# Group-normalised multi-head self-attention block with output projection and residual

A Trainium2 kernel in raw Bass, and a series of changes to it. Each change is traced through the code, then its result is given.

The kernel runs 64 iterations of one head pair each. Step `x` attends with one head over eight key-tile slots while the next head is prepared in the three `fill` PSUM banks. The tensor engine issues logits, value products and numbered `fill` units. The scalar engine computes exponentials and the high parts of split operands, and the vector and gpsimd engines compute the low parts, row maxima, sums and normalisation. Each `fill` unit raises `fill_ready` when written and `fill_free` when consumed, so a unit can reuse a bank only after the unit three places earlier has been freed. Further semaphores order the probability tiles, the weight and input loads, and the single `xs` buffer that prepares the next batch.

## The inputs

The reference program's inputs, by name, type and shape:

~~~text
x: float32 [16, 512, 32, 32]
L0_conv_gn_scale: float32 [512]
L0_conv_gn_bias: float32 [512]
L0_conv_w_qkv: float32 [1536, 512]
L0_conv_b_qkv: float32 [1536]
L0_conv_w_proj: float32 [512, 512]
L0_conv_b_proj: float32 [512]
~~~

## The kernel

This version passes the check below. Parts that the changes do not touch are left out, as marked.

~~~python
from contextlib import ExitStack
import concourse.bass as bass
from concourse import mybir
F32 = mybir.dt.float32
F32R = mybir.dt.float32r
F16 = mybir.dt.float16
ALU = mybir.AluOpType
ACT = mybir.ActivationFunctionType
AX = mybir.AxisListType
B, C, T = 16, 512, 1024
HEADS, DH = 8, 64
GROUPS, EPS = 32, 1e-5
P = 128
KT = C // P
PAIRS = HEADS // 2
ITERS = B * PAIRS
NS = T // P
HALF = 512
QK_SCALE = float(DH) ** -0.25
XN_MAX = 128.0
V_RANGE = 32768.0
P_SHIFT = 4 * 0.6931471805599453
VW = 2 * DH + 2
OT_BANK = 3
PL_ON_DVE = (7,)
MAX_EARLY = [(tt, 0) for tt in range(NS // 2)]
MAX_ORDER = MAX_EARLY + [(tt, u) for tt in range(NS) for u in (0, 1) if (tt, u) not in MAX_EARLY]
def slots_of(i_static, x, tail, prep, xprep):
    y = 1 - x
    row_maxima = iter([("max", y, tt, u) for tt, u in MAX_ORDER] if prep else [])
    def maxima(n):
        return [u for _, u in zip(range(n), row_maxima)]
    if x == 0:
        slots = [
            [("mean",)] * xprep + [("qk", y, 0)],
            [("qk", y, 1)] + [("var",)] * xprep + maxima(2),
            maxima(3),
            maxima(2) + [("ot", 0)] * tail + maxima(1),
            maxima(2) + [("ot", 1)] * tail + maxima(1),
            maxima(3) + [("proj", 0)] * tail,
            maxima(2) + [("proj", 1)] * tail,
            [("m", y)] + [("proj", 2)] * tail + [("vt", 1)] + [("proj", 3)] * tail,
        ]
    else:
        slots = [
            [("qk", y, 0)] * prep + [("proj", 4)] * tail,
            [("qk", y, 1)] * prep + [("proj", 5)] * tail,
            [("proj", 6)] * tail + maxima(2),
            maxima(2) + [("v", 0)] * prep + maxima(1),
            maxima(2) + [("v", 1)] * prep + maxima(1),
            maxima(4) + [("vt", 0)] * prep,
            maxima(4) + [("proj", 7)] * tail,
            [("m", y)] * prep,
        ]
    return slots
class Part:
    def __init__(self, base, first, last, tail, prep, xprep, steps=(0, 1)):
        self.base, self.first, self.last = base, first, last
        self.tail, self.prep, self.xprep, self.steps = tail, prep, xprep, steps
# ... lines 60 to 71 left out
    def number(self, i, u, x):
        return self.base + (i - self.first) * self.per + self.index[u, x]
    def start(self, i):
        return self.base + (i - self.first) * self.per
    def bank(self, u, x):
        return (self.base + self.index[u, x]) % 3
def parts_after(base):
    parts = []
    def add(first, last, **k):
        parts.append(Part(parts[-1].end if parts else base, first, last, **k))
    add(-1, -1, tail=False, prep=True, xprep=False, steps=(1,))
# ... lines 83 to 88 left out
def attention_block(nc, x_in, gn_scale, gn_bias, w_qkv, b_qkv, w_proj, b_proj,
                    ident_in, group_in, mask_in, out, w_dram):
    ctx = ExitStack()
    def sb(name, shape, dt=F32):
        return ctx.enter_context(nc.sbuf_tensor(name, shape, dt))
    def sem(name):
        return ctx.enter_context(nc.semaphore(name))
    with ctx:
# ... lines 97 to 140 left out
        logits = ctx.enter_context(nc.psum_tensor("logits", [P, T], F32))
        o_ps = ctx.enter_context(nc.psum_tensor("o_ps", [P, 3 * HALF], F32))
        fill = [ctx.enter_context(nc.psum_tensor(f"fill{k}", [P, HALF], F32)) for k in range(3)]
# ... lines 144 to 155 left out
        wp_in = sem("wp_in")
        xs_in = sem("xs_in")
        acc_in = sem("acc_in")
        acc_out = sem("acc_out")
        dup_q = [sem(f"dup_q{x}") for x in range(2)]
        logits_ready = sem("logits_ready")
        pv_done = sem("pv_done")
        exp_done = sem("exp_done")
        ph_done = sem("ph_done")
        pl_dve = sem("pl_dve")
        pl_pool = sem("pl_pool")
        qk_hi = sem("qk_hi")
        k_copied = sem("k_copied")
        q_lo = sem("q_lo")
        vt_hi = sem("vt_hi")
        at_hi = sem("at_hi")
        o_low_done = sem("o_low_done")
        r_done = sem("r_done")
        o_sum_done = sem("o_sum_done")
        o_n_done = sem("o_n_done")
        neg_done = sem("neg_done")
        bn_done = sem("bn_done")
# ... lines 178 to 180 left out
        xn_hi = sem("xn_hi")
        xn_lo = sem("xn_lo")
        raw = [p_f[:, k * HALF:(k + 1) * HALF] for k in range(2)]
        gamma = p_f[:, 2 * HALF:3 * HALF]
# ... lines 185 to 190 left out
        NQK, NV, NP = HEADS, PAIRS, KT
        NW = NQK + NV + NP
        def w_rows(n):
            if n < NQK:
                r = n * 3 * DH
                return [(w_qkv[r:r + P, :], b_qkv[r:r + P], 0, P)]
            if n < NQK + NV:
                return [(w_qkv[r:r + DH, :], b_qkv[r:r + DH], x * DH, DH)
                        for x in range(2) for r in [(2 * (n - NQK) + x) * 3 * DH + 2 * DH]]
            r = (n - NQK - NV) * P
            return [(w_proj[r:r + P, :], b_proj[r:r + P], 0, P)]
        def w_loads(n):
            return len(w_rows(n))
# ... lines 204 to 214 left out
        def for_parts(eng, body):
            for part in parts:
                if part.first == part.last:
                    body(part, part.first)
                else:
                    with eng.Fori(part.first, part.last + 1) as i:
                        body(part, i)
        def wait(eng, s, value):
            if isinstance(value, int) and value <= 0:
                return
            eng.wait_ge(s, value)
        def o_tile(tt, a, b):
            at = (tt // OT_BANK) * HALF + (tt % OT_BANK) * VW
            return o_ps[:, at + a:at + b]
        def o_tiles(a, b):
            return o_ps[:, :].rearrange("p (g w) -> p g w", g=3)[:, :, 0:OT_BANK * VW] \
                .rearrange("p g (t w) -> p g t w", t=OT_BANK)[:, :, :, a:b]
        def nine(t):
            return t[:, :].rearrange("p (g t d) -> p g t d", g=3, t=OT_BANK)
        def v_cols(x, a, b):
            return v_t[x][:, :].rearrange("p (s w) -> p s w", s=NS)[:, :, a:b]
        def xn_at(t, batch, j, a, n):
            return t[:, bass.ds((batch % 2) * (KT * T) + j * T + a, n)]
        def wait_low(eng, n, s):
            k, s4 = (n, s - 4) if s >= 4 else (n - 1, s + 4)
            on_dve = s4 in PL_ON_DVE
            same = [t for t in range(NS) if (t in PL_ON_DVE) == on_dve]
            count = k * len(same) + same.index(s4) + 1
            wait(eng, pl_dve if on_dve else pl_pool, count)
        def wait_low_of(eng, n, s):
            on_dve = s in PL_ON_DVE
            same = [t for t in range(NS) if (t in PL_ON_DVE) == on_dve]
            eng.wait_ge(pl_dve if on_dve else pl_pool, n * len(same) + same.index(s) + 1)
        def wait_apart(eng, s, value):
            if isinstance(value, int):
                return wait(eng, s, value)
            value = eng.to_reg(value)
            eng.wait_ge(const_set, 6 + CONST_DVE)
            eng.wait_ge(s, value)
        block = ctx.enter_context(nc.Block())
        @block.sync
        def _(eng):
# ... lines 257 to 265 left out
            for n in range(NW):
# ... lines 267 to 270 left out
                if n == 3:
                    for o in range(KT):
                        eng.dma_start(acc[:, o * T:(o + 1) * T], x_in[0, o * P:(o + 1) * P, :])\
                            .then_inc(acc_in, 16)
                    eng.dma_start(xs[:, :], x_in[0, 0:P, :]).then_inc(xs_in, 16)
            for j in range(1, KT):
                eng.wait_ge(xn_lo, j)
                eng.dma_start(xs[:, :], x_in[0, j * P:(j + 1) * P, :]).then_inc(xs_in, 16)
            for k in range(2):
                eng.wait_ge(w_stored[k], 16 * NW)
            eng.dma_start(w_qk[0][:, :].bitcast(F32), w_dram[0, :, 0, :]).then_inc(wqk_in[0], 16)
            eng.dma_start(w_v[:, :].bitcast(F32), w_dram[0, :, 2, :]).then_inc(wv_in, 16)
            def loads(part, i, closes=False, more_x=True):
                if i_max(part) < ITERS - 1:
                    wait(eng, qk_hi, 4 * (2 * i + 1) + 4)
                    eng.dma_start(w_qk[1][:, :].bitcast(F32), w_dram[(i + 1) % PAIRS, :, 1, :]).then_inc(wqk_in[1], 16)
                if more_x:
                    wait(eng, xn_lo, KT + i + 1)
                    k = i + 1
                    eng.dma_start(xs[:, :], x_in[k // PAIRS + 1, bass.ds((k % PAIRS) * P, P), :])\
                        .then_inc(xs_in, 16)
                if i_max(part) < ITERS - 2:
                    wait(eng, qk_hi, 4 * (2 * i + 2) + 4)
                    eng.dma_start(w_qk[0][:, :].bitcast(F32), w_dram[(i + 2) % PAIRS, :, 0, :]).then_inc(wqk_in[0], 16)
                    wait(eng, vt_hi, 2 * (i + 1) + 1)
                    eng.dma_start(w_v[:, :].bitcast(F32), w_dram[(i + 2) % PAIRS, :, 2, :]).then_inc(wv_in, 16)
                if part.first >= 0:
                    if part.tail:
                        wait(eng, fill_ready, part.number(i, ("proj", 2 * KT - 1), 1) + 1)
                    eng.dma_start(w_p[:, :].bitcast(F32), w_dram[i % PAIRS, :, 3, :]).then_inc(wp_in, 16)
                if closes:
                    finish_batch(part, i)
            def i_max(part):
                return part.last
            def finish_batch(part, i):
                b = i // PAIRS
                for o in range(KT):
                    u = ("proj", 2 * o + 1)
                    eng.wait_ge(fill_free, part.number(i, u, 0 if o < 2 else 1) + 1)
                    eng.dma_start(out[b - 1, o * P:(o + 1) * P, :], acc[:, o * T:(o + 1) * T])\
                        .then_inc(acc_out, 16)
                for o in range(KT):
                    eng.wait_ge(acc_out, 16 * KT * b)
                    eng.dma_start(acc[:, o * T:(o + 1) * T], x_in[b, o * P:(o + 1) * P, :])\
                        .then_inc(acc_in, 16)
            main = parts[2]
# ... lines 317 to 334 left out
        def _(eng):
# ... lines 336 to 340 left out
            eng.memset(p_bias[:, :], 0.0).then_inc(const_set, 1)
            def inverse_std(n, number):
                eng.wait_ge(fill_free, number + 1)
                wait(eng, y_done, n)
                eng.tensor_tensor(rstd[:, :], var_eps[:, :], minus_half[:, :], ALU.pow)\
                    .then_inc(rstd_done, 1)
            def norm_tile(n, batch, j):
                eng.wait_ge(xn_hi, n + 1)
                eng.tensor_tensor(xn_at(xn_l, batch, j, 0, T), xs[:, :],
                                  xn_at(xn_h, batch, j, 0, T).bitcast(F32), ALU.subtract)\
                    .then_inc(xn_lo, 1)
            eng.wait_ge(const_set, 6 + CONST_DVE)
            for j in range(KT):
                inverse_std(j, number_of["var", j])
                norm_tile(j, 0, j)
            def low_parts(i, x, s):
                g = (2 * i + x) * NS + s
                eng.wait_ge(ph_done, g + 1)
                wait(eng, pv_done, g - 3)
                r = (s % 4) * T
                eng.tensor_tensor(p_l[:, r:r + T], p_f[:, r:r + T], p_h[:, r:r + T], ALU.subtract)\
                    .then_inc(pl_pool, 1)
            def body(part, i):
                if part.first < 0:
                    return
                for x in range(2):
                    for s in range(NS):
                        if x == 0 and s == 1 and part.xprep:
                            inverse_std(i + KT, part.number(i, ("var",), 0))
                        if s not in PL_ON_DVE:
                            low_parts(i, x, s)
                        if x == 0 and s == 4 and part.xprep:
                            norm_tile(i + KT, i // PAIRS + 1, i % PAIRS)
            for_parts(eng, body)
        @block.scalar
        def _(eng):
            eng.wait_ge(const_set, 6 + CONST_DVE)
            for n in range(NW):
                u = number_of["wt", n]
                eng.wait_ge(fill_ready, u + 1)
                if n >= 2:
                    eng.wait_ge(w_stored[n % 2], 32 * (n // 2))
                ps = fill[u % 3]
                if n < NQK:
                    eng.activation(st_h[n % 2], ps[:, :], ACT.Copy, scale=QK_SCALE).then_inc(wt_hi, 1)
                elif n < NQK + NV:
                    eng.activation(st_h[n % 2], ps[:, :], ACT.Copy).then_inc(wt_hi, 1)
                else:
                    o = n - NQK - NV
                    if o == 0:
                        eng.wait_ge(w_steps, W_STEPS)
                    if o >= 1:
                        eng.wait_ge(fill_ready, number_of["pb", o - 1] + 1)
                    eng.activation(wt_f, ps[:, :], ACT.Copy).then_inc(wt_raw, 1)
                    for k in range(KT):
                        a = eng.activation(st_h[n % 2][:, k * P:(k + 1) * P], ps[:, k * P:(k + 1) * P],
                                           ACT.Copy, scale=v_inv[:, k:k + 1])
                    a.then_inc(wt_hi, 1)
                wait(eng, wt_hi, n + 1)
                wait(eng, fill_free, u + 1)
                for part, st in enumerate((st_h, st_l)):
                    if n < NQK:
# ... lines 403 to 412 left out
            def norm_tile(n, batch, j):
                wait_apart(eng, y_done, n + 1)
                eng.activation(xn_at(xn_h, batch, j, 0, T), xs[:, :], ACT.Copy).then_inc(xn_hi, 1)
            for j in range(KT):
                norm_tile(j, 0, j)
            def body(part, i):
                att = part.first >= 0
                for x in part.steps:
                    y = 1 - x
                    n = 2 * i + x
                    def high_parts(n, s):
                        g, r = n * NS + s, (s % 4) * T
                        eng.wait_ge(exp_done, g + 1)
                        wait(eng, pv_done, g - 3)
                        eng.activation(p_h[:, r:r + T], p_f[:, r:r + T], ACT.Copy).then_inc(ph_done, 1)
                    def second_k(half):
                        c = half * HALF
                        eng.wait_ge(qk_hi, 4 * (n + 1) + 2 * half + 2)
                        eng.activation(a_k[y][0:DH, c:c + HALF], a_k[y][DH:P, c:c + HALF].bitcast(F32),
                                       ACT.Copy).then_inc(k_copied, 1)
                    def of_unit(u):
                        ps = fill[part.bank(u, x)]
                        if u[0] in ("qk", "vt", "ot"):
                            wait_apart(eng, fill_ready, part.number(i, u, x) + 1)
                        if u[0] == "qk":
                            h, c = u[1], u[2] * HALF
                            head = (n + 1) % HEADS
                            for dst, to in ((a_q[h], 0), (a_k[h], DH)):
                                eng.activation(dst[to:to + DH, c:c + HALF], ps[to:to + DH, :],
                                               ACT.Identity,
                                               bias=qk_bias[to:to + DH, bass.ds(head, 1)])\
                                    .then_inc(qk_hi, 1)
                        elif u[0] == "vt":
                            eng.activation(v_cols(u[1], 0, DH),
                                           ps[:, :].rearrange("p (s d) -> p s d", s=NS), ACT.Copy)\
                                .then_inc(vt_hi, 1)
                        elif u[0] == "ot":
                            c = u[1] * HALF
                            eng.activation(at_h[:, c:c + HALF], ps[:, :], ACT.Copy).then_inc(at_hi, 1)
                    for s in range(NS):
                        units = part.slots[x][s]
                        if s == 1 and ("qk", y, 1) in units:
                            of_unit(("qk", y, 1))
                        if att:
                            g = n * NS + s
                            r = (s % 4) * T
                            eng.wait_ge(logits_ready, g + 1)
                            wait(eng, exp_done, g - 3)
                            wait(eng, ph_done, g - 3)
                            wait_low(eng, n, s)
                            eng.activation(p_f[:, r:r + T], logits[:, :], ACT.Exp, bias=p_shift[:, :])\
                                .then_inc(exp_done, 1)
                        if s == 1 and (att and not (x == 0 and part.first == 0)):
                            eng.wait_ge(pv_done, n * NS)
                            wait(eng, o_sum_done, n - 1)
                            eng.wait_ge(r_done, n)
                            eng.activation(nine(o_low), o_tiles(DH + 1, 2 * DH + 1), ACT.Copy)\
                                .then_inc(o_low_done, 1)
                        for u in units:
                            if u[0] in ("vt", "ot"):
                                of_unit(u)
                        if s == 1 and ("qk", y, 1) in units:
                            second_k(1)
                        if att:
                            high_parts(n, s)
                        if s == 2 and ("qk", y, 1) in part.slots[x][1]:
                            eng.wait_ge(qk_hi, 4 * (n + 1) + 4)
                            eng.dma_start(b_q[y][0:DH, :].bitcast(F32), a_q[y][0:DH, :].bitcast(F32))\
                                .then_inc(dup_q[y], 16)
                        if s == 0 and ("qk", y, 0) in units:
                            of_unit(("qk", y, 0))
                            second_k(0)
                        if x == 0 and s == 3 and part.xprep:
                            norm_tile(i + KT, i // PAIRS + 1, i % PAIRS)
            for_parts(eng, body)
            last = 2 * ITERS
            eng.wait_ge(pv_done, last * NS)
            eng.wait_ge(o_sum_done, last - 1)
            eng.wait_ge(r_done, last)
            eng.activation(nine(o_low), o_tiles(DH + 1, 2 * DH + 1), ACT.Copy).then_inc(o_low_done, 1)
            for h in range(2):
                u = epilogue + h
                eng.wait_ge(fill_ready, u + 1)
                eng.activation(at_h[:, h * HALF:(h + 1) * HALF], fill[u % 3][:, :], ACT.Copy)\
                    .then_inc(at_hi, 1)
        @block.vector
        def _(eng):
# ... lines 500 to 507 left out
            def step(a):
                nonlocal count
                count += 1
                a.then_inc(w_steps, 1)
                eng.wait_ge(w_steps, count)
# ... lines 513 to 562 left out
            def stats(n):
                eng.wait_ge(xs_in, 16 * (n + 1))
                for h in range(2):
                    a = eng.bn_stats(bn[:, 6 * h:6 * h + 6], xs[:, h * HALF:(h + 1) * HALF])
                a.then_inc(bn_done, 1)
                wait_apart(eng, bn_done, 2 * n + 1)
                eng.bn_aggr(mv[:, :], bn[:, :]).then_inc(bn_done, 1)
            def mean_unit(n, number, bank):
                eng.wait_ge(fill_ready, number + 1)
                eng.tensor_copy(g_mean[:, :], fill[bank][:, 0:1]).then_inc(fill_free, 1)
                eng.wait_ge(fill_free, number + 1)
                eng.tensor_tensor(dev[:, :], mv[:, 0:1], g_mean[:, :], ALU.subtract).then_inc(x_steps, 1)
                eng.wait_ge(x_steps, 3 * n + 1)
                eng.tensor_tensor(var_in[:, :], dev[:, :], dev[:, :], ALU.mult).then_inc(x_steps, 1)
                eng.wait_ge(x_steps, 3 * n + 2)
                eng.tensor_tensor(var_in[:, :], var_in[:, :], mv[:, 1:2], ALU.add).then_inc(x_steps, 1)
            def var_unit(n, number, bank):
                eng.wait_ge(fill_ready, number + 1)
                eng.tensor_scalar(var_eps[:, :], fill[bank][:, 0:1], EPS, None, ALU.add)\
                    .then_inc(fill_free, 1)
            def normalise(n):
                eng.wait_ge(rstd_done, n + 1)
                eng.tensor_scalar(xs[:, :], xs[:, :], g_mean[:, 0:1], rstd[:, 0:1],
                                  ALU.subtract, ALU.mult).then_inc(y_done, 1)
            for j in range(KT):
                stats(j)
                mean_unit(j, number_of["mean", j], number_of["mean", j] % 3)
                var_unit(j, number_of["var", j], number_of["var", j] % 3)
                normalise(j)
            def low_parts(n, s):
                g = n * NS + s
                eng.wait_ge(ph_done, g + 1)
                wait(eng, pv_done, g - 3)
                r = (s % 4) * T
                eng.tensor_tensor(p_l[:, r:r + T], p_f[:, r:r + T], p_h[:, r:r + T], ALU.subtract)\
                    .then_inc(pl_dve, 1)
            def row_sums(n):
                eng.wait_ge(pv_done, (n + 1) * NS)
                wait(eng, o_n_done, n)
                eng.reciprocal(r_sum[:, :].rearrange("p (g t a) -> p g t a", g=3, a=1),
                               o_tiles(DH, DH + 1)).then_inc(r_done, 1)
            def output(n):
                eng.wait_ge(o_low_done, n + 1)
                eng.tensor_tensor(nine(o_sum), o_tiles(0, DH), nine(o_low), ALU.add)\
                    .then_inc(o_sum_done, 1)
            def normed(n, x):
                eng.wait_ge(o_sum_done, n + 1)
                eng.wait_ge(r_done, n + 1)
                dst = o_n[:, :].rearrange("p (t c) -> p t c", t=NS)[:, :, x * DH:(x + 1) * DH]
                src = o_sum[:, 0:NS * DH].rearrange("p (t d) -> p t d", t=NS)
                rs = r_sum[:, 0:NS].rearrange("p (t a) -> p t a", a=1).to_broadcast([P, NS, DH])
                eng.tensor_tensor(dst, src, rs, ALU.mult).then_inc(o_n_done, 1)
            def attention_sum(u, number, bank, part, i, b):
# ... lines 616 to 621 left out
                eng.scalar_tensor_tensor(acc[:, c:c + HALF], fill[bank][:, :],
                                         p_bias[:, bass.ds(p * KT + o, 1)], acc[:, c:c + HALF],
                                         ALU.add, ALU.add).then_inc(fill_free, 1)
            def unit(part, i, x, u):
                n = 2 * i + x
                number, bank = part.number(i, u, x), part.bank(u, x)
                ps = fill[bank]
                if u[0] == "qk":
                    h, half = u[1], u[2]
                    c = half * HALF
                    head = (n + 1) % HEADS
                    eng.wait_ge(qk_hi, 4 * (n + 1) + 2 * half + 1)
                    eng.scalar_tensor_tensor(a_q[h][DH:P, c:c + HALF], ps[0:DH, :],
                                             qk_bias[0:DH, bass.ds(head, 1)],
                                             a_q[h][0:DH, c:c + HALF].bitcast(F32), ALU.add, ALU.subtract)\
                        .then_inc(q_lo, 1)
                    eng.wait_ge(qk_hi, 4 * (n + 1) + 2 * half + 2)
                    eng.scalar_tensor_tensor(b_k[h][0:DH, c:c + HALF], ps[DH:P, :],
                                             qk_bias[DH:P, bass.ds(head, 1)],
                                             a_k[h][DH:P, c:c + HALF].bitcast(F32), ALU.add, ALU.subtract)\
                        .then_inc(fill_free, 1)
                elif u[0] == "max":
                    _, h, tt, half = u
                    eng.wait_ge(fill_ready, number + 1)
                    if (tt, half) == MAX_ORDER[0]:
                        wait(eng, neg_done, n + 1)
                    eng.tensor_reduce(row_max[:, 2 * tt + half:2 * tt + half + 1], ps[:, :], AX.X, ALU.max)\
                        .then_inc(fill_free, 1)
                    if (tt, half) == MAX_ORDER[-1]:
                        eng.wait_ge(fill_free, number + 1)
                        eng.tensor_reduce(neg_max[:, :], row_max[:, :].rearrange("p (t h) -> p t h", h=2),
                                          AX.X, ALU.max, negate=True).then_inc(neg_done, 1)
                elif u[0] == "m":
                    h = u[1]
                    eng.wait_ge(fill_ready, number + 1)
                    src = ps[0:NS, 0:P].rearrange("j (a c) -> j a c", a=1).to_broadcast([NS, NS, P])
                    eng.tensor_tensor(b_q[h][DH:DH + NS, :].rearrange("j (a c) -> j a c", a=NS), src,
                                      own_tile[:, :].rearrange("j (a c) -> j a c", a=NS), ALU.mult)\
                        .then_inc(fill_free, 1)
                elif u[0] == "v":
                    eng.wait_ge(fill_ready, number + 1)
                    eng.tensor_copy(v_f[:, u[1] * HALF:(u[1] + 1) * HALF], ps[:, :]).then_inc(fill_free, 1)
                elif u[0] == "vt":
                    h = u[1]
                    eng.wait_ge(vt_hi, n + 2 if x == 0 else n + 2)
                    eng.tensor_tensor(v_cols(h, DH + 1, 2 * DH + 1),
                                      ps[:, :].rearrange("p (s d) -> p s d", s=NS),
                                      v_cols(h, 0, DH), ALU.subtract).then_inc(fill_free, 1)
                elif u[0] == "ot":
                    c = u[1] * HALF
                    eng.wait_ge(at_hi, 2 * (i - 1) + u[1] + 1)
                    eng.tensor_tensor(at_l[:, c:c + HALF], ps[:, :], at_h[:, c:c + HALF].bitcast(F32),
                                      ALU.subtract).then_inc(fill_free, 1)
                elif u[0] == "proj":
                    attention_sum(u, number, bank, part, i, (i - 1) // PAIRS)
                elif u[0] == "mean":
                    mean_unit(i + KT, number, bank)
                elif u[0] == "var":
                    var_unit(i + KT, number, bank)
            def body(part, i):
                att = part.first >= 0
                for x in part.steps:
                    n = 2 * i + x
                    for s in range(NS):
                        prev = NS - 1 if s == 0 else s - 1
                        first_step = part.first == 0 and x == 0
                        if x == 0 and s == 0 and part.xprep:
                            stats(i + KT)
                        if att and prev in PL_ON_DVE and not (s == 0 and first_step):
                            low_parts(n - 1 if s == 0 else n, prev)
                        units = part.slots[x][s]
                        if s == 1 and ("qk", 1 - x, 1) in units:
                            unit(part, i, x, units[0])
                            units = units[1:]
                        if units[:1] == [("var",)]:
                            unit(part, i, x, units[0])
                            units = units[1:]
                        if s == 1 and att and not first_step:
                            row_sums(n - 1)
                            if units:
                                unit(part, i, x, units[0])
                                units = units[1:]
                            output(n - 1)
                        for u in units:
                            unit(part, i, x, u)
                        if s == 1 and att and not first_step:
                            normed(n - 1, 1 - x)
                        if x == 0 and s == 2 and part.xprep:
                            normalise(i + KT)
            for_parts(eng, body)
            last = 2 * ITERS
            if NS - 1 in PL_ON_DVE:
                low_parts(last - 1, NS - 1)
            row_sums(last - 1)
            output(last - 1)
            normed(last - 1, 1)
            for h in range(2):
                u = epilogue + h
                c = h * HALF
                eng.wait_ge(at_hi, 2 * (ITERS - 1) + h + 1)
                eng.tensor_tensor(at_l[:, c:c + HALF], fill[u % 3][:, :], at_h[:, c:c + HALF].bitcast(F32),
                                  ALU.subtract).then_inc(fill_free, 1)
            for k in range(2 * KT):
                u = epilogue + 2 + k
                attention_sum(("proj", k), u, u % 3, None, ITERS, B - 1)
        @block.tensor
        def _(eng):
            def bank_free(number):
                wait(eng, fill_free, number - 2)
            eng.wait_ge(const_loaded, 16 * (5 + NW + NV))
            eng.wait_ge(const_set, 6 + CONST_DVE)
# ... lines 733 to 755 left out
            def mean_unit(n, number, bank):
                bank_free(number)
                eng.wait_ge(bn_done, 2 * n + 2)
                eng.matmul(fill[bank][:, 0:1], group_mean[:, :], mv[:, 0:1], start=True, stop=True)\
                    .then_inc(fill_ready, 1)
            def var_unit(n, number, bank):
                bank_free(number)
                eng.wait_ge(x_steps, 3 * n + 3)
                eng.matmul(fill[bank][:, 0:1], group_mean[:, :], var_in[:, :], start=True, stop=True)\
                    .then_inc(fill_ready, 1)
            for j in range(KT):
                mean_unit(j, number_of["mean", j], number_of["mean", j] % 3)
                var_unit(j, number_of["var", j], number_of["var", j] % 3)
            def project(ps, w, batch, half, third):
                products = [(k, wp, xp) for k in range(KT) for wp, xp in ((0, xn_h), (0, xn_l), (1, xn_h))]
                n = len(products)
                for m in range(third * n // 3, (third + 1) * n // 3):
                    k, wp, xp = products[m]
                    c = wp * C + k * P
                    a = eng.matmul(ps[:, :], w[:, c:c + P], xn_at(xp, batch, k, half * HALF, HALF),
                                   start=m == 0, stop=m == n - 1)
                return a
            def out_product(u, bank):
                o, h = u[1] // 2, u[1] % 2
                c = h * HALF
                for m, (wp, ap) in enumerate(((0, at_h), (0, at_l), (1, at_h))):
                    a = eng.matmul(fill[bank][:, :], w_p[:, wp * C + o * P:wp * C + (o + 1) * P],
                                   ap[:, c:c + HALF], start=m == 0, stop=m == 2)
                a.then_inc(fill_ready, 1)
            def turn_output(u, bank):
                for k in range(4):
                    tt = 4 * u[1] + k
                    a = eng.transpose(fill[bank][:, k * P:(k + 1) * P], o_n[:, tt * P:(tt + 1) * P],
                                      ident[:, :])
                a.then_inc(fill_ready, 1)
            def unit(part, i, x, u):
                number, bank = part.number(i, u, x), part.bank(u, x)
                n = 2 * i + x
                ps = fill[bank]
                if u[0] == "mean":
                    return mean_unit(i + KT, number, bank)
                if u[0] == "var":
                    return var_unit(i + KT, number, bank)
                after = {("vt", 0): ("v", 1), ("proj", 0): ("ot", 1)}.get(u)
                due = part.index[u, x] - 2
                if after is not None:
                    due = max(due, part.index[after, x] + 1)
                (wait_apart if u[0] == "vt" else wait)(eng, fill_free, part.start(i) + due)
                if u[0] == "vt":
                    h = u[1]
                    r = h * DH
                    for s in range(NS):
                        a = eng.transpose(ps[:, s * DH:(s + 1) * DH], v_f[r:r + DH, s * P:(s + 1) * P],
                                          ident[r:r + DH, r:r + DH])
                    a.then_inc(fill_ready, 1)
                elif u[0] == "max":
                    _, y, tt, half = u
                    if (tt, half) == MAX_ORDER[0]:
                        eng.wait_ge(q_lo, 2 * (n + 1) + 1)
                        eng.wait_ge(k_copied, 2 * (n + 1) + 1)
                    if (tt, half) == MAX_ORDER[len(MAX_EARLY)]:
                        eng.wait_ge(q_lo, 2 * (n + 1) + 2)
                        eng.wait_ge(k_copied, 2 * (n + 1) + 2)
                    eng.matmul(ps[:, :], a_q[y][:, tt * P:(tt + 1) * P],
                               a_k[y][:, half * HALF:(half + 1) * HALF], start=True, stop=True)\
                        .then_inc(fill_ready, 1)
                elif u[0] == "m":
                    eng.wait_ge(neg_done, n + 2)
                    eng.transpose(ps[0:NS, 0:P], neg_max[:, :], ident[:, :]).then_inc(fill_ready, 1)
                elif u[0] == "ot":
                    if u[1] == 0:
                        eng.wait_ge(o_n_done, 2 * i)
                    turn_output(u, bank)
                elif u[0] == "proj":
                    if u[1] == 0:
                        eng.wait_ge(wp_in, 16 * i)
                    out_product(u, bank)
            def pieces_of(units):
                out = [(u, None) for u in units]
                for k, u in enumerate(units):
                    if u[0] in ("qk", "v"):
                        out[k] = (u, 2)
                        out.insert(max(0, k - 1), (u, 1))
                        out.insert(max(0, k - 2), (u, 0))
                        break
                return out
            def piece(part, i, x, u, third):
                if third is None:
                    unit(part, i, x, u)
                    return
                ps = fill[part.bank(u, x)]
                if u[0] == "qk":
                    w, pair, half, loaded = w_qk[u[1]], i + x, u[2], wqk_in[u[1]]
                else:
                    w, pair, half, loaded = w_v, i + 1, u[1], wv_in
                if third == 0:
                    wait(eng, fill_free, part.start(i) + part.index[u, x] - 2)
                    if half == 0:
                        eng.wait_ge(loaded, 16 * (pair + 1))
                        if u[:2] == ("qk", 0):
                            eng.wait_ge(xn_lo, KT * (pair // PAIRS) + KT)
                a = project(ps, w, pair // PAIRS, half, third)
                if third == 2:
                    a.then_inc(fill_ready, 1)
            def scores(part, i, x, s):
                n = 2 * i + x
                g = n * NS + s
                if s == 0:
                    if x == 1:
                        eng.wait_ge(fill_free, part.number(i, ("m", 1), 0) + 1)
                    else:
                        eng.wait_ge(fill_free, part.start(i))
                    eng.wait_ge(dup_q[x], 16 * (i + 1))
                wait(eng, exp_done, g)
                for h in range(2):
                    c = h * HALF
                    eng.matmul(logits[:, c:c + HALF], a_k[x][:, s * P:(s + 1) * P], a_q[x][:, c:c + HALF],
                               start=True, stop=False)
                    a = eng.matmul(logits[:, c:c + HALF], b_k[x][0:DH + NS, s * P:(s + 1) * P],
                                   b_q[x][0:DH + NS, c:c + HALF], start=False, stop=True)
                a.then_inc(logits_ready, 1)
            def values(n, x, s, first, end):
                g = n * NS + s
                if first == 0:
                    if s == 0:
                        wait(eng, o_sum_done, n)
                    wait_low_of(eng, n, s)
                r = (s % 4) * T
                v = v_t[x]
                for tt in range(first, end):
                    c = r + tt * P
                    eng.matmul(o_tile(tt, 0, DH + 1), p_l[:, c:c + P], v[:, s * VW:s * VW + DH + 1],
                               start=s == 0 and tt % OT_BANK == 0, stop=False, skip_group_check=True)
                    a = eng.matmul(o_tile(tt, 0, 2 * DH + 1), p_h[:, c:c + P], v[:, s * VW:s * VW + 2 * DH + 1],
                                   start=False, stop=s == NS - 1, skip_group_check=True)
                if end == NS:
                    a.then_inc(pv_done, 1)
            def body(part, i):
                att = part.first >= 0
                for x in part.steps:
                    n = 2 * i + x
                    for s in range(NS):
                        units = pieces_of(part.slots[x][s])
                        if not att:
                            for u in units:
                                piece(part, i, x, *u)
                            continue
                        pn, px, ps = (n, x, s - 2) if s >= 2 else (n - 1, 1 - x, NS - 2 + s)
                        has_values = not (part.first == 0 and x == 0 and s < 2)
                        done = 0 if has_values else NS
                        if s == 0 and has_values:
                            values(pn, px, ps, 0, NS)
                            done = NS
                        if s == 1:
                            for u in [u for u in units if u[0][0] in ("qk", "var")]:
                                piece(part, i, x, *u)
                            units = [u for u in units if u[0][0] not in ("qk", "var")]
                        scores(part, i, x, s)
                        if s == 1 and has_values:
                            values(pn, px, ps, 0, NS)
                            done = NS
                        for k, u in enumerate(units):
                            piece(part, i, x, *u)
                            upto = (k + 1) * NS // len(units)
                            if upto > done and not (s == 2 and k == 0):
                                values(pn, px, ps, done, upto)
                                done = upto
                        if done < NS:
                            values(pn, px, ps, done, NS)
# ... lines 925 to 927 left out
            values(last - 1, 1, NS - 1, 0, NS)
            eng.wait_ge(o_n_done, last)
            for h in range(2):
                bank_free(epilogue + h)
# ... lines 932 to 938 left out
CONST_DVE = 1 + 4
_LOADS = [1] * HEADS + [2] * PAIRS + [1] * KT
W_SEEN = [16 * sum(_LOADS[m] for m in range(n % 2, n + 1, 2)) for n in range(len(_LOADS))]
W_STEPS = 2 * HEADS + 6 * PAIRS - 0
def kernel(x, L0_conv_gn_scale, L0_conv_gn_bias, L0_conv_w_qkv, L0_conv_b_qkv, L0_conv_w_proj,
# ... lines 944 to 965 left out
    args = [nc.dram_tensor(k, a.shape, F32, kind="ExternalInput").ap() for k, a in arrays.items()]
    out = nc.dram_tensor("out", (B, C, T), F32, kind="ExternalOutput").ap()
    w_dram = nc.dram_tensor("w_dram", (PAIRS, P, 4, 2 * C), F32, kind="Internal").ap()
# ... lines 969 to 972 left out
~~~

## The check

Each version is built for the chip and then run in the instruction-level simulator with its race detector on. The run must end, and the outputs must be finite and agree with the reference within bounds. A version can fail by a data race (a PSUM bank conflict among them), a semaphore race, a deadlock, NaN or inf, wrong values, a read of memory that it has not written, or a refusal by the build. The simulator fills memory that was never written with NaN and refuses most reads of bytes that still belong to an earlier tile.

## Change 1, to the kernel above

~~~diff
--- before.py
+++ after.py
@@ -32,14 +32,14 @@
         return [u for _, u in zip(range(n), row_maxima)]
     if x == 0:
         slots = [
-            [("mean",)] * xprep + [("qk", y, 0)],
-            [("qk", y, 1)] + [("var",)] * xprep + maxima(2),
+            [("qk", y, 0)],
+            [("qk", y, 1)] + [("mean",)] * xprep + maxima(2),
             maxima(3),
-            maxima(2) + [("ot", 0)] * tail + maxima(1),
+            maxima(2) + [("ot", 0)] * tail + [("var",)] * xprep + maxima(1),
             maxima(2) + [("ot", 1)] * tail + maxima(1),
             maxima(3) + [("proj", 0)] * tail,
             maxima(2) + [("proj", 1)] * tail,
-            [("m", y)] + [("proj", 2)] * tail + [("vt", 1)] + [("proj", 3)] * tail,
+            [("vt", 1), ("m", y)] + [("proj", 2), ("proj", 3)] * tail,
         ]
     else:
         slots = [
@@ -284,11 +284,6 @@
                 if i_max(part) < ITERS - 1:
                     wait(eng, qk_hi, 4 * (2 * i + 1) + 4)
                     eng.dma_start(w_qk[1][:, :].bitcast(F32), w_dram[(i + 1) % PAIRS, :, 1, :]).then_inc(wqk_in[1], 16)
-                if more_x:
-                    wait(eng, xn_lo, KT + i + 1)
-                    k = i + 1
-                    eng.dma_start(xs[:, :], x_in[k // PAIRS + 1, bass.ds((k % PAIRS) * P, P), :])\
-                        .then_inc(xs_in, 16)
                 if i_max(part) < ITERS - 2:
                     wait(eng, qk_hi, 4 * (2 * i + 2) + 4)
                     eng.dma_start(w_qk[0][:, :].bitcast(F32), w_dram[(i + 2) % PAIRS, :, 0, :]).then_inc(wqk_in[0], 16)
@@ -298,6 +293,11 @@
                     if part.tail:
                         wait(eng, fill_ready, part.number(i, ("proj", 2 * KT - 1), 1) + 1)
                     eng.dma_start(w_p[:, :].bitcast(F32), w_dram[i % PAIRS, :, 3, :]).then_inc(wp_in, 16)
+                if more_x:
+                    wait(eng, xn_lo, KT + i + 1)
+                    k = i + 1
+                    eng.dma_start(xs[:, :], x_in[k // PAIRS + 1, bass.ds((k % PAIRS) * P, P), :])\
+                        .then_inc(xs_in, 16)
                 if closes:
                     finish_batch(part, i)
             def i_max(part):
@@ -365,11 +365,11 @@
                     return
                 for x in range(2):
                     for s in range(NS):
-                        if x == 0 and s == 1 and part.xprep:
-                            inverse_std(i + KT, part.number(i, ("var",), 0))
                         if s not in PL_ON_DVE:
                             low_parts(i, x, s)
-                        if x == 0 and s == 4 and part.xprep:
+                        if x == 0 and s == 3 and part.xprep:
+                            inverse_std(i + KT, part.number(i, ("var",), 0))
+                        if x == 0 and s == 5 and part.xprep:
                             norm_tile(i + KT, i // PAIRS + 1, i % PAIRS)
             for_parts(eng, body)
         @block.scalar
@@ -482,7 +482,7 @@
                         if s == 0 and ("qk", y, 0) in units:
                             of_unit(("qk", y, 0))
                             second_k(0)
-                        if x == 0 and s == 3 and part.xprep:
+                        if x == 0 and s == 5 and part.xprep:
                             norm_tile(i + KT, i // PAIRS + 1, i % PAIRS)
             for_parts(eng, body)
             last = 2 * ITERS
@@ -596,12 +596,11 @@
                 r = (s % 4) * T
                 eng.tensor_tensor(p_l[:, r:r + T], p_f[:, r:r + T], p_h[:, r:r + T], ALU.subtract)\
                     .then_inc(pl_dve, 1)
-            def row_sums(n):
+            def output(n):
                 eng.wait_ge(pv_done, (n + 1) * NS)
                 wait(eng, o_n_done, n)
                 eng.reciprocal(r_sum[:, :].rearrange("p (g t a) -> p g t a", g=3, a=1),
                                o_tiles(DH, DH + 1)).then_inc(r_done, 1)
-            def output(n):
                 eng.wait_ge(o_low_done, n + 1)
                 eng.tensor_tensor(nine(o_sum), o_tiles(0, DH), nine(o_low), ALU.add)\
                     .then_inc(o_sum_done, 1)
@@ -685,34 +684,29 @@
                     for s in range(NS):
                         prev = NS - 1 if s == 0 else s - 1
                         first_step = part.first == 0 and x == 0
+                        if att and prev in PL_ON_DVE and not (s == 0 and first_step):
+                            low_parts(n - 1 if s == 0 else n, prev)
                         if x == 0 and s == 0 and part.xprep:
                             stats(i + KT)
-                        if att and prev in PL_ON_DVE and not (s == 0 and first_step):
-                            low_parts(n - 1 if s == 0 else n, prev)
                         units = part.slots[x][s]
                         if s == 1 and ("qk", 1 - x, 1) in units:
                             unit(part, i, x, units[0])
                             units = units[1:]
-                        if units[:1] == [("var",)]:
+                        if units[:1] == [("mean",)]:
                             unit(part, i, x, units[0])
                             units = units[1:]
                         if s == 1 and att and not first_step:
-                            row_sums(n - 1)
-                            if units:
-                                unit(part, i, x, units[0])
-                                units = units[1:]
                             output(n - 1)
                         for u in units:
                             unit(part, i, x, u)
                         if s == 1 and att and not first_step:
                             normed(n - 1, 1 - x)
-                        if x == 0 and s == 2 and part.xprep:
+                        if x == 0 and s == 4 and part.xprep:
                             normalise(i + KT)
             for_parts(eng, body)
             last = 2 * ITERS
             if NS - 1 in PL_ON_DVE:
                 low_parts(last - 1, NS - 1)
-            row_sums(last - 1)
             output(last - 1)
             normed(last - 1, 1)
             for h in range(2):
@@ -907,9 +901,9 @@
                             values(pn, px, ps, 0, NS)
                             done = NS
                         if s == 1:
-                            for u in [u for u in units if u[0][0] in ("qk", "var")]:
+                            for u in [u for u in units if u[0][0] in ("qk", "mean")]:
                                 piece(part, i, x, *u)
-                            units = [u for u in units if u[0][0] not in ("qk", "var")]
+                            units = [u for u in units if u[0][0] not in ("qk", "mean")]
                         scores(part, i, x, s)
                         if s == 1 and has_values:
                             values(pn, px, ps, 0, NS)
~~~

The change runs `mean`, `var`, `inverse_std`, `normalise` and both `norm_tile` calls later, puts `vt` before `m`, issues the `xs` load after the `w_p` load, and folds `row_sums` into `output`. Two things are to be checked: whether every engine meets the `mean` and `var` units in an order that lets each wait be met, and whether `xs` is reloaded only after its last reader and before `stats` needs it.

The tensor engine issues `mean` before `scores` of slot 1 and `var` in slot 3. `mean` waits for `bn_done`, raised by `stats` in vector slot 0. `var` waits for `x_steps >= 3 * n + 3`, raised by the vector's `mean` unit, which stands before `output(n - 1)`. The gpsimd engine enters `inverse_std` after `low_parts` of tile 3, while slot 3's `values` needs only tile 1. `normalise` ends vector slot 4, and both `norm_tile` calls stand in slot 5. Each wait names work that its producer reaches without the waiter.

`xs` is read by `stats`, rewritten by `normalise`, read by the scalar copy that raises `xn_hi`, and read last by the gpsimd subtraction. That subtraction waits for `xn_hi` and raises `xn_lo`. The load waits for `xn_lo >= KT + i + 1`, the count of tile `KT + i`, so all readers are done.

Ahead of it the sync queue now waits for `proj` 7, in odd slot 6 of iteration `i`. Nothing in iteration `i` needs this load; its `stats` runs in iteration `i + 1`.

Verdict: it passes the check.

Result: the version passed the check.

## Change 2, on top of change 1

~~~diff
--- before.py
+++ after.py
@@ -33,13 +33,13 @@
     if x == 0:
         slots = [
             [("qk", y, 0)],
-            [("qk", y, 1)] + [("mean",)] * xprep + maxima(2),
+            [("qk", y, 1), ("vt", 1)] + [("mean",)] * xprep + maxima(2),
             maxima(3),
             maxima(2) + [("ot", 0)] * tail + [("var",)] * xprep + maxima(1),
             maxima(2) + [("ot", 1)] * tail + maxima(1),
             maxima(3) + [("proj", 0)] * tail,
             maxima(2) + [("proj", 1)] * tail,
-            [("vt", 1), ("m", y)] + [("proj", 2), ("proj", 3)] * tail,
+            [("m", y)] + [("proj", 2), ("proj", 3)] * tail,
         ]
     else:
         slots = [
@@ -360,13 +360,21 @@
                 r = (s % 4) * T
                 eng.tensor_tensor(p_l[:, r:r + T], p_f[:, r:r + T], p_h[:, r:r + T], ALU.subtract)\
                     .then_inc(pl_pool, 1)
+            def second_k(n, y, half):
+                c = half * HALF
+                wait_apart(eng, qk_hi, 4 * n + 2 * half + 2)
+                eng.tensor_copy(a_k[y][0:DH, c:c + HALF], a_k[y][DH:P, c:c + HALF].bitcast(F32))\
+                    .then_inc(k_copied, 1)
             def body(part, i):
-                if part.first < 0:
-                    return
-                for x in range(2):
+                for x in part.steps:
                     for s in range(NS):
-                        if s not in PL_ON_DVE:
+                        y = 1 - x
+                        if s == 1 and ("qk", y, 1) in part.slots[x][s]:
+                            second_k(2 * i + x + 1, y, 1)
+                        if part.first >= 0 and s not in PL_ON_DVE:
                             low_parts(i, x, s)
+                        if s == 0 and ("qk", y, 0) in part.slots[x][s]:
+                            second_k(2 * i + x + 1, y, 0)
                         if x == 0 and s == 3 and part.xprep:
                             inverse_std(i + KT, part.number(i, ("var",), 0))
                         if x == 0 and s == 5 and part.xprep:
@@ -425,11 +433,6 @@
                         eng.wait_ge(exp_done, g + 1)
                         wait(eng, pv_done, g - 3)
                         eng.activation(p_h[:, r:r + T], p_f[:, r:r + T], ACT.Copy).then_inc(ph_done, 1)
-                    def second_k(half):
-                        c = half * HALF
-                        eng.wait_ge(qk_hi, 4 * (n + 1) + 2 * half + 2)
-                        eng.activation(a_k[y][0:DH, c:c + HALF], a_k[y][DH:P, c:c + HALF].bitcast(F32),
-                                       ACT.Copy).then_inc(k_copied, 1)
                     def of_unit(u):
                         ps = fill[part.bank(u, x)]
                         if u[0] in ("qk", "vt", "ot"):
@@ -453,6 +456,9 @@
                         units = part.slots[x][s]
                         if s == 1 and ("qk", y, 1) in units:
                             of_unit(("qk", y, 1))
+                            eng.wait_ge(qk_hi, 4 * (n + 1) + 4)
+                            eng.dma_start(b_q[y][0:DH, :].bitcast(F32), a_q[y][0:DH, :].bitcast(F32))\
+                                .then_inc(dup_q[y], 16)
                         if att:
                             g = n * NS + s
                             r = (s % 4) * T
@@ -471,17 +477,10 @@
                         for u in units:
                             if u[0] in ("vt", "ot"):
                                 of_unit(u)
-                        if s == 1 and ("qk", y, 1) in units:
-                            second_k(1)
                         if att:
                             high_parts(n, s)
-                        if s == 2 and ("qk", y, 1) in part.slots[x][1]:
-                            eng.wait_ge(qk_hi, 4 * (n + 1) + 4)
-                            eng.dma_start(b_q[y][0:DH, :].bitcast(F32), a_q[y][0:DH, :].bitcast(F32))\
-                                .then_inc(dup_q[y], 16)
                         if s == 0 and ("qk", y, 0) in units:
                             of_unit(("qk", y, 0))
-                            second_k(0)
                         if x == 0 and s == 5 and part.xprep:
                             norm_tile(i + KT, i // PAIRS + 1, i % PAIRS)
             for_parts(eng, body)
@@ -692,15 +691,11 @@
                         if s == 1 and ("qk", 1 - x, 1) in units:
                             unit(part, i, x, units[0])
                             units = units[1:]
-                        if units[:1] == [("mean",)]:
-                            unit(part, i, x, units[0])
-                            units = units[1:]
                         if s == 1 and att and not first_step:
                             output(n - 1)
+                            normed(n - 1, 1 - x)
                         for u in units:
                             unit(part, i, x, u)
-                        if s == 1 and att and not first_step:
-                            normed(n - 1, 1 - x)
                         if x == 0 and s == 4 and part.xprep:
                             normalise(i + KT)
             for_parts(eng, body)
@@ -901,9 +896,9 @@
                             values(pn, px, ps, 0, NS)
                             done = NS
                         if s == 1:
-                            for u in [u for u in units if u[0][0] in ("qk", "mean")]:
+                            for u in [u for u in units if u[0][0] == "qk"]:
                                 piece(part, i, x, *u)
-                            units = [u for u in units if u[0][0] not in ("qk", "mean")]
+                            units = [u for u in units if u[0][0] != "qk"]
                         scores(part, i, x, s)
                         if s == 1 and has_values:
                             values(pn, px, ps, 0, NS)
~~~

The change moves `second_k` to the gpsimd queue, issues the `b_q` copy right after the second `qk` unit, moves `("vt", 1)` to slot 1, and places `mean` after `output` and `normed`. Two things are to be checked: whether writes to `a_k[y][0:DH]` and `b_q[y]` follow the last `scores` reads of them, and whether `v_t[1]` is rewritten only after the previous step's `values`.

Slot 7's `scores` of head `y` precede the new `qk` matmuls on the tensor queue, and matmuls complete in order. `second_k` and the `b_q` copy both wait for `qk_hi`, which follows `fill_ready` of `qk`, so these writes come after the reads. In slot 1 `values` of tile 7 precedes `vt`, and the scalar engine waits for `pv_done >= n * NS` before writing `v_t[1]`. That holds too.

The gpsimd queue is a third place. In slot 0 of iteration 0, `low_parts(i, x, s)` stands directly before `second_k(2 * i + x + 1, y, 0)`. `low_parts` covers 128 partitions, so core 4 reads partitions 64 to 79. `second_k` moves `a_k[y][DH:P]` to `a_k[y][0:DH]`, so core 0 reads those same partitions.

`second_k` waits only for `qk_hi`, which needs no `pl_pool` count of this tile. The Trainium skill's page "GPSIMD Engine Reference" says a core starts the next instruction once its own share is finished. Two cores can therefore read the same sixteen partitions at once, unsynchronised.

Verdict: it fails with a data race.

Result: the version failed with a data race.

~~~text
RaceCondition: Serialization hazard (Pool instruction with Q7 core 4 reading SBUF partitions 64-79 then Pool instruction with Q7 core 0 reading SBUF partitions 64-79): the earlier instruction is Pool instruction #22 and engine Pool is only synchronized with Pool instructions through #21 when the current instruction issues; two Q7 cores both reading, or both writing, the same 16 SBUF partitions at the same time can corrupt data and hang the Pool engine (seen on trn2 hardware). Make the Pool engine wait for the earlier instruction's completion before it issues the current one.
Earlier instruction:
I-523 :  PL TensorTensor wait:S[ph_done]>=1 out=[dt.float16@p_l_set:[[4096, 128], [1, 1024]]] in=[dt.float32@p_f_set:[[4096, 128], [1, 1024]], dt.float16@p_h_set:[[4096, 128], [1, 1024]]] op=AluOpType.subtract  update:S[pl_pool]++1
[cut]
~~~

## Change 3, on top of change 1

~~~diff
--- before.py
+++ after.py
@@ -33,13 +33,13 @@
     if x == 0:
         slots = [
             [("qk", y, 0)],
-            [("qk", y, 1)] + [("mean",)] * xprep + maxima(2),
+            [("qk", y, 1), ("vt", 1)] + [("mean",)] * xprep + maxima(2),
             maxima(3),
             maxima(2) + [("ot", 0)] * tail + [("var",)] * xprep + maxima(1),
             maxima(2) + [("ot", 1)] * tail + maxima(1),
             maxima(3) + [("proj", 0)] * tail,
             maxima(2) + [("proj", 1)] * tail,
-            [("vt", 1), ("m", y)] + [("proj", 2), ("proj", 3)] * tail,
+            [("m", y)] + [("proj", 2), ("proj", 3)] * tail,
         ]
     else:
         slots = [
@@ -165,7 +165,7 @@
         pl_dve = sem("pl_dve")
         pl_pool = sem("pl_pool")
         qk_hi = sem("qk_hi")
-        k_copied = sem("k_copied")
+        k_copied = [[sem(f"k_copied{x}{half}") for half in range(2)] for x in range(2)]
         q_lo = sem("q_lo")
         vt_hi = sem("vt_hi")
         at_hi = sem("at_hi")
@@ -428,8 +428,8 @@
                     def second_k(half):
                         c = half * HALF
                         eng.wait_ge(qk_hi, 4 * (n + 1) + 2 * half + 2)
-                        eng.activation(a_k[y][0:DH, c:c + HALF], a_k[y][DH:P, c:c + HALF].bitcast(F32),
-                                       ACT.Copy).then_inc(k_copied, 1)
+                        eng.dma_start(a_k[y][0:DH, c:c + HALF].bitcast(F32),
+                                      a_k[y][DH:P, c:c + HALF].bitcast(F32)).then_inc(k_copied[y][half], 16)
                     def of_unit(u):
                         ps = fill[part.bank(u, x)]
                         if u[0] in ("qk", "vt", "ot"):
@@ -462,6 +462,10 @@
                             wait_low(eng, n, s)
                             eng.activation(p_f[:, r:r + T], logits[:, :], ACT.Exp, bias=p_shift[:, :])\
                                 .then_inc(exp_done, 1)
+                        if s == 1 and ("qk", y, 1) in units:
+                            second_k(1)
+                            eng.dma_start(b_q[y][0:DH, :].bitcast(F32), a_q[y][0:DH, :].bitcast(F32))\
+                                .then_inc(dup_q[y], 16)
                         if s == 1 and (att and not (x == 0 and part.first == 0)):
                             eng.wait_ge(pv_done, n * NS)
                             wait(eng, o_sum_done, n - 1)
@@ -471,14 +475,8 @@
                         for u in units:
                             if u[0] in ("vt", "ot"):
                                 of_unit(u)
-                        if s == 1 and ("qk", y, 1) in units:
-                            second_k(1)
                         if att:
                             high_parts(n, s)
-                        if s == 2 and ("qk", y, 1) in part.slots[x][1]:
-                            eng.wait_ge(qk_hi, 4 * (n + 1) + 4)
-                            eng.dma_start(b_q[y][0:DH, :].bitcast(F32), a_q[y][0:DH, :].bitcast(F32))\
-                                .then_inc(dup_q[y], 16)
                         if s == 0 and ("qk", y, 0) in units:
                             of_unit(("qk", y, 0))
                             second_k(0)
@@ -692,15 +690,11 @@
                         if s == 1 and ("qk", 1 - x, 1) in units:
                             unit(part, i, x, units[0])
                             units = units[1:]
-                        if units[:1] == [("mean",)]:
-                            unit(part, i, x, units[0])
-                            units = units[1:]
                         if s == 1 and att and not first_step:
                             output(n - 1)
+                            normed(n - 1, 1 - x)
                         for u in units:
                             unit(part, i, x, u)
-                        if s == 1 and att and not first_step:
-                            normed(n - 1, 1 - x)
                         if x == 0 and s == 4 and part.xprep:
                             normalise(i + KT)
             for_parts(eng, body)
@@ -806,10 +800,10 @@
                     _, y, tt, half = u
                     if (tt, half) == MAX_ORDER[0]:
                         eng.wait_ge(q_lo, 2 * (n + 1) + 1)
-                        eng.wait_ge(k_copied, 2 * (n + 1) + 1)
+                        eng.wait_ge(k_copied[y][0], 16 * (i + 1 + x))
                     if (tt, half) == MAX_ORDER[len(MAX_EARLY)]:
                         eng.wait_ge(q_lo, 2 * (n + 1) + 2)
-                        eng.wait_ge(k_copied, 2 * (n + 1) + 2)
+                        eng.wait_ge(k_copied[y][1], 16 * (i + 1 + x))
                     eng.matmul(ps[:, :], a_q[y][:, tt * P:(tt + 1) * P],
                                a_k[y][:, half * HALF:(half + 1) * HALF], start=True, stop=True)\
                         .then_inc(fill_ready, 1)
@@ -901,9 +895,9 @@
                             values(pn, px, ps, 0, NS)
                             done = NS
                         if s == 1:
-                            for u in [u for u in units if u[0][0] in ("qk", "mean")]:
+                            for u in [u for u in units if u[0][0] == "qk"]:
                                 piece(part, i, x, *u)
-                            units = [u for u in units if u[0][0] not in ("qk", "mean")]
+                            units = [u for u in units if u[0][0] != "qk"]
                         scores(part, i, x, s)
                         if s == 1 and has_values:
                             values(pn, px, ps, 0, NS)
~~~

The change makes `second_k` a DMA with one `k_copied` semaphore per head and half, issues both slot-1 copies after the exponential, moves `("vt", 1)` from slot 7 to slot 1, and moves `mean` and `normed` within slot 1. Two things are to be checked: whether `16 * (i + 1 + x)` counts exactly the copies that the row-maximum matmuls need, and whether `v_t[1]` is rewritten only after the previous step's `values`.

Head 1 is copied in even steps from iteration 0, so step `(i, 0)` has issued `i + 1` copies per half. Head 0 is copied in odd steps from iteration -1, giving `i + 2` at step `(i, 1)`. `16 * (i + 1 + x)` equals both totals, so every issued copy must have landed. The first four maxima read only half 0 of `a_k`; `MAX_ORDER[4]`, `(0, 1)`, adds the wait for half 1.

`second_k(1)` waits for `qk_hi >= 4 * (n + 1) + 4`, which also covers the `a_q[y]` source of the `b_q` copy behind it. The old rows' last `scores` precede `qk` on the tensor queue, and the Trainium skill's page "TensorE: Matmul & The Clock Gate" says MATMULs complete in program order.

In slot 1 the tensor engine issues `qk`, `scores`, `values` of tile 7, then `vt`. The scalar engine writes `v_t[1]` after `pv_done >= n * NS`, and the vector engine after `vt_hi`. `normed` needs only the `o_sum_done` and `r_done` that `output` has just raised.

Verdict: it passes the check.

Result: the version passed the check.

## Change 4, to the kernel above

~~~diff
--- before.py
+++ after.py
@@ -22,7 +22,7 @@
 P_SHIFT = 4 * 0.6931471805599453
 VW = 2 * DH + 2
 OT_BANK = 3
-PL_ON_DVE = (7,)
+PL_ON_DVE = (6,)
 MAX_EARLY = [(tt, 0) for tt in range(NS // 2)]
 MAX_ORDER = MAX_EARLY + [(tt, u) for tt in range(NS) for u in (0, 1) if (tt, u) not in MAX_EARLY]
 def slots_of(i_static, x, tail, prep, xprep):
@@ -687,9 +687,12 @@
                         first_step = part.first == 0 and x == 0
                         if x == 0 and s == 0 and part.xprep:
                             stats(i + KT)
+                        units = part.slots[x][s]
+                        if units[:1] == [("m", 1 - x)]:
+                            unit(part, i, x, units[0])
+                            units = units[1:]
                         if att and prev in PL_ON_DVE and not (s == 0 and first_step):
                             low_parts(n - 1 if s == 0 else n, prev)
-                        units = part.slots[x][s]
                         if s == 1 and ("qk", 1 - x, 1) in units:
                             unit(part, i, x, units[0])
                             units = units[1:]
~~~

The change gives the vector engine the low part of tile 6 instead of tile 7, and has it run the `m` unit before that `low_parts` call. Two things are to be checked: whether the tensor engine can reach `m` without the `low_parts` that now follows it, and whether the `pl_dve` and `pl_pool` counts still name the right tile for every reader and rewriter.

In slot 7 the tensor queue holds `scores` of tile 7, then `m`, then `values` of tile 5; `values` of tile 6 comes in slot 0 of the next step. `scores` waits for the exponential of tile 6, which needs the low part of tile 2. `m` waits for `neg_done >= n + 2`, raised after the last maximum in slot 6. None of these needs `low_parts(n, 6)`. That call waits for `ph_done` of tile 6 and `pv_done >= n * NS + 3`, which is `values` of tile 2 in slot 4.

With `(6,)` the vector engine raises `pl_dve` once a step and the gpsimd engine raises `pl_pool` seven times, for tiles 0 to 5 and 7. Tile 6 is count `n + 1`, awaited by the next slot 0 `values` and by the slot 2 exponential that overwrites its `p_f` columns. Tile 7 is count `7 * n + 7`, awaited in slots 1 and 3. The branch `NS - 1 in PL_ON_DVE` is not taken, and tile 6 of the last step is split in that step's slot 7.

Verdict: it passes the check.

Result: the version passed the check.
